# A change to a kernel

A Trainium2 kernel in raw Bass. Each change is traced through the code before it is run; then its result is given, and at the end why.

## The inputs

From the reference program:

~~~python
kernel_name = 'mk_flamingo_gated_d1_seqx_r4_a47b34'
~~~

The reference program's inputs, by name, type and shape:

~~~text
x: float32 [8, 100, 256]
ctx_1024: float32 [8, 361, 256]
g_xattn: float32 [1]
g_ffn: float32 [1]
L0_xattn_wq_w: float32 [256, 256]
L0_xattn_wk_w: float32 [256, 256]
L0_xattn_wv_w: float32 [256, 256]
L0_xattn_dense_w: float32 [256, 256]
L0_xattn_wq_b: float32 [256]
L0_xattn_wk_b: float32 [256]
L0_xattn_wv_b: float32 [256]
L0_xattn_dense_b: float32 [256]
L0_ffn_w1: float32 [1024, 256]
L0_ffn_b1: float32 [1024]
L0_ffn_w2: float32 [256, 1024]
L0_ffn_b2: float32 [256]
~~~

## The kernel

This version passes the check below. Parts that the changes do not touch are left out, as marked.

~~~python
from contextlib import ExitStack
import numpy as np
import concourse.bass as bass
from concourse import mybir
F32 = mybir.dt.float32
BF16 = mybir.dt.bfloat16
I32 = mybir.dt.int32
ALU = mybir.AluOpType
ACT = mybir.ActivationFunctionType
AX_X = mybir.AxisListType.X
NB, LQ, D = 8, 100, 256
LK, NH, DH = 361, 16, 16
F = 1024
P = 128
CH = D // P
FCH = F // P
KEYS = [121, 120, 120]
KOFF = [0, 121, 241]
NC = len(KEYS)
G = 4
UNITS = (NH // G) * NC
KQ = LK + LQ
EPS = 1e-5
SCALE = DH ** -0.5
TWO_ONES = float(np.array([0x3F803F80], np.uint32).view(np.float32)[0])
ROUND = 1.5 * 2.0 ** 23
QMAX = 127.0
TERMS = [(0, 0), (0, 1), (0, 2), (1, 0), (1, 1), (2, 0)]
NT = len(TERMS)
TR = NT * DH
# ... lines 31 to 36 stand in the diff
    ctx = ExitStack()
    with ctx:
        def sb(name, shape, dt=F32):
            return ctx.enter_context(nc.sbuf_tensor(name, shape, dt))
        def pb(name, shape, dt=F32):
            return ctx.enter_context(nc.psum_tensor(name, shape, dt))
        def sem(name):
            return ctx.enter_context(nc.semaphore(name))
        def pair(name):
            return [sem(f"{name}{n}") for n in range(2)]
# ... lines 47 to 53 stand in the diff
        w1_sb = sb("w1_sb", [P, CH, F])
        w2_sb = sb("w2_sb", [P, FCH, D])
# ... lines 56 to 67 stand in the diff
        ident = sb("ident", [P, P])
        identb = sb("identb", [P, P], BF16)
        ones = sb("ones", [P, P])
        bst = sb("bst", [LQ, NB, 6])
        mv = sb("mv", [LQ, NB, 2])
        ve = sb("ve", [LQ, NB])
        rstd = sb("rstd", [LQ, NB])
        nt = sb("nt", [LQ, 3, NB])
        xn = sb("xn", [LQ, D])
        xnT = sb("xnT", [P, CH, LQ])
        kqf = sb("kqf", [P, CH * KQ])
        res = sb("res", [P, CH * KQ])
        parts = sb("parts", [P, 3, CH * KQ], BF16)
        stk_k_flat = sb("stk_k", [TR + MR, RING * NH * LK], BF16)
        stk_k = stk_k_flat[:, :].rearrange("r (o h k) -> r o h k", o=RING, h=NH)
        stk_q = sb("stk_q", [TR + MR, RING, NH, LQ], BF16)
# ... lines 84 to 89 stand in the diff
        rden = sb("rden", [LQ, NH])
        cn = sb("cn", [LQ, D])
        cnT = sb("cnT", [P, CH, LQ])
        wsum = sb("wsum", [P, 2])
        wmean = sb("wmean", [P, 2])
        wscale = sb("wscale", [P, 2])
        wdeq = sb("wdeq", [P, 2])
        wjunk = sb("wjunk", [P, CH * F])
        wt = sb("wt", [P, 2, CH * F])
# ... lines 99 to 112 left out
        q1T = sb("q1T", [P, CH, LQ], BF16)
# ... lines 114 to 118 left out
        q2T = sb("q2T", [P, FCH, LQ], BF16)
        xb2 = sb("xb2", [LQ, 2, D])
        yo = sb("yo", [LQ, 2, D])
        ps_t = pb("ps_t", [P, 2, 512])
# ... lines 123 to 137 stand in the diff
        tanh_done = sem("tanh_done")
# ... lines 139 to 145 stand in the diff
        dve = sem("dve")
        pool = sem("pool")
        xn_ready = sem("xn_ready")
        p0_done = sem("p0_done")
        r1_done = sem("r1_done")
# ... lines 151 to 159 stand in the diff
        pv_done = sem("pv_done")
        raw_done = sem("raw_done")
        full = pair("full")
        free = pair("free")
# ... lines 164 to 171 left out
        y_ready = sem("y_ready")
        K0_AT, XT_AT, K1_AT, Q_AT = 3, 3, 4, 4
# ... lines 174 to 179 stand in the diff
            def __init__(self, n, base):
                self.n, self.base = n, base
                self.kqv = n + 2 < NB
                self.maxs = -1 <= n < NB - 1
                self.attn = 0 <= n < NB
                self.up = 0 <= n - 1 < NB
# ... lines 186 to 193 stand in the diff
            def bank(self, name):
                return (self.base + self.names.index(name)) % 2
            def before(self, name):
                return (self.base + self.names.index(name)) // 2
            def step_before(self):
                return (self.base - 1) % 2, (self.base - 1) // 2 + 1
        STEPS, at = [], 0
# ... lines 201 to 206 left out
        def take(eng, st, name):
            wait(eng, free[st.bank(name)], st.before(name))
            return ps_m[st.bank(name)]
        def given(eng, st, name):
            eng.wait_ge(full[st.bank(name)], st.before(name) + 1)
            return ps_m[st.bank(name)]
        def rows_of(part, of):
            return [t for t, term in enumerate(TERMS) if term[of] == part]
        def wait_stacks(eng, b):
            eng.wait_ge(stacked[b % RING], STACKS * (b // RING + 1))
        block = ctx.enter_context(nc.Block())
        @block.sync
# ... lines 219 to 232 stand in the diff
                    sp.wait_ge(t_full, UNITS * (b - RING + 1))
                for t in rows_of(part, 0):
                    sp.dma_start(stk_k[t:TR:NT, b % RING].rearrange("d h k -> d (h k)"), parts[:, part, 0:CH * LK]
                                 ).then_inc(stacked[b % RING], 16)
                for t in rows_of(part, 1):
                    sp.dma_start(stk_q[t:TR:NT, b % RING].rearrange("d h k -> d (h k)"), parts[:, part, CH * LK:CH * KQ]
                                 ).then_inc(stacked[b % RING], 16)
            def maxima(b, st):
                sp.wait_ge(free[st.bank("mT")], st.before("mT") + 1)
# ... lines 242 to 259 stand in the diff
                    sp.dma_start(out[b - 2], yo[:, b % 2]).then_inc(out_done[b % 2], 16)
            for st in STEPS:
# ... lines 262 to 265 left out
        def _(gp):
            n = [0]
            def link(ins):
# ... lines 269 to 280 stand in the diff
            gp.wait_ge(consts, 2)
            def residue(b, part):
                if part == 1:
                    gp.wait_ge(p0_done, b + 1)
                    nc.gpsimd.tensor_tensor(res[:, :], kqf[:, :], parts[:, 0], ALU.subtract).then_inc(r1_done, 1)
# ... lines 286 to 301 stand in the diff
            def up(b):
                gp.wait_ge(factors, b + 1)
                link(nc.gpsimd.tensor_scalar(xq[:, :], xc[:, :], fq[:, 0:1], ROUND, ALU.mult, ALU.add))
                nc.gpsimd.tensor_scalar(q1[:, :], xq[:, :], 1.0, -ROUND, ALU.mult, ALU.add).then_inc(q1_ready, 1)
            def down(b):
                gp.wait_ge(hq_ready, b + 1)
# ... lines 308 to 330 stand in the diff
        def _(act):
            act.sem_inc(exp_done, 2)
            act.sem_inc(raw_done, 1)
            def k_evict(b, st, c):
                ps = given(act, st, f"K{c}")
                if c == 0:
                    wait(act, r1_done, b)
                nc.scalar.activation(kqf[:, c * LK:(c + 1) * LK], ps[:, 0:LK], ACT.Identity,
                                     bias=col_sb[:, 0, c:c + 1]).then_inc(free[st.bank(f"K{c}")], 1)
            def q_evict(b, st):
                ps = given(act, st, "Q")
                nc.scalar.activation(kqf[:, CH * LK:CH * LK + LQ], ps[:, 0:LQ], ACT.Identity, bias=col_sb[:, 1, 0:1])
                nc.scalar.activation(kqf[:, CH * LK + LQ:CH * KQ], ps[:, LQ:2 * LQ], ACT.Identity,
                                     bias=col_sb[:, 1, 1:2]).then_inc(free[st.bank("Q")], 1)
            def xT_evict(b, st):
                ps = given(act, st, "xT")
                nc.scalar.activation(xnT[:, :, :], ps[:, 0:CH * LQ].rearrange("p (c q) -> p c q", c=CH),
                                     ACT.Copy).then_inc(free[st.bank("xT")], 1)
            def part0(b, st):
                act.wait_ge(free[st.bank("Q")], st.before("Q") + 1)
                act.wait_ge(free[st.bank("K1")], st.before("K1") + 1)
                before = b - 1
                if b != 0:
                    wait_stacks(act, before)
                nc.scalar.activation(parts[:, 0], kqf[:, :], ACT.Copy).then_inc(p0_done, 1)
            def part1(b):
                act.wait_ge(r1_done, b + 1)
                nc.scalar.activation(parts[:, 1], res[:, :], ACT.Copy).then_inc(p1_done, 1)
            def exps(b, u):
                c = u % NC
                act.wait_ge(t_full, UNITS * b + u + 1)
# ... lines 362 to 368 stand in the diff
                ps = given(act, st, "q1T").bitcast(BF16)
                nc.scalar.activation(q1T[:, :, :], ps[:, 0:CH * LQ].rearrange("p (c q) -> p c q", c=CH),
                                     ACT.Copy).then_inc(free[st.bank("q1T")], 1)
# ... lines 372 to 378 left out
            def to_steps(b):
                act.wait_ge(factors, b + 2)
                nc.scalar.activation(hq[:, :], hg[:, :], ACT.Copy, scale=fq[:, 1:2], bias=ROUND).then_inc(hq_ready, 1)
            def q2T_evict(st):
# ... lines 383 to 394 stand in the diff
                        xT_evict(b + 2, st)
                    if st.kqv and u == Q_AT:
# ... lines 397 to 407 left out
                if st.attn:
                    act.wait_ge(pv_done, 3 + UNITS * (b + 1))
                    nc.scalar.activation(raw[:, :, :], ps_o[:, 0:NH // G * LQ].rearrange("p (g q) -> p g q", q=LQ),
                                         ACT.Copy).then_inc(raw_done, 1)
                if st.up:
                    gelu(b - 1, st)
# ... lines 414 to 427 stand in the diff
        @block.vector
        def _(dv):
            n = [0]
            def link(ins, between=None):
                n[0] += 1
                ins.then_inc(dve, 1)
                if between:
                    between()
                dv.wait_ge(dve, n[0])
            V = nc.vector
            def rsqrt(y, v, t0, t1, between=None):
                link(V.tensor_scalar(y.bitcast(I32), v.bitcast(I32), -0.5, float(0x5F3759DF), ALU.mult, ALU.add), between)
                for _ in range(3):
# ... lines 441 to 455 stand in the diff
                V.tensor_scalar(xn[:, :], x_sb[:, b, :],
                                mv[:, b, 0:1], rstd[:, b:b + 1], ALU.subtract, ALU.mult).then_inc(xn_ready, 1)
            def maxes(b, lo, hi):
                for s in range(lo, hi):
                    dv.wait_ge(s_full, NH * b + s + 1)
                    V.reduce_max(mx[:, s:s + 1], ps_s[0:LQ, s % 3, 0:LK], AX_X).then_inc(s_read, 1)
            def minus_max(b):
                dv.wait_ge(s_read, NH * (b + 1))
# ... lines 464 to 478 stand in the diff
                    last = V.tensor_tensor(
                        va[0:KEYS[c], b % 2, c, :, 0:DH],
                        ps[0:KEYS[c], (c % 2) * D:(c % 2) * D + D].rearrange("k (h d) -> k h d", d=DH),
                        bv[0:KEYS[c], :].rearrange("k (h d) -> k h d", d=DH), ALU.add)
                last.then_inc(free[st.bank(name)], 1)
            def normalize(b, st):
                ps = given(dv, st, "rawT")[0:LQ, :].rearrange("q (s e) -> q s e", e=32)
                link(V.reciprocal(rden[:, :], ps[:, :, DH]))
                V.tensor_tensor(cn[:, :].rearrange("q (s d) -> q s d", d=DH), ps[:, :, 0:DH],
# ... lines 488 to 495 stand in the diff
                n[0] += 1
                V.bn_stats(bstf[:, :], x1[:, b % 2]).then_inc(dve, 1)
# ... lines 498 to 513 left out
            def scales(up, down, between):
# ... lines 515 to 519 left out
                V.scalar_tensor_tensor(out=dq[:, o], in0=am[:, o], scalar=1e-5 / QMAX, in1=wdeq[0:LQ, o],
                                       op0=ALU.max, op1=ALU.mult)
                V.scalar_tensor_tensor(out=fq[:, o], in0=inv[:, o], scalar=QMAX * 1e5, in1=rs[:, o],
# ... lines 523 to 528 stand in the diff
            def result(b, st):
                ps = given(dv, st, "y")
                if b >= 2:
                    dv.wait_ge(out_done[b % 2], 16 * (b // 2))
                V.scalar_tensor_tensor(out=yo[:, b % 2], in0=ps[0:LQ, 0:D], scalar=dq[:, 1:2], in1=xb2[:, b % 2],
# ... lines 534 to 541 stand in the diff
                    place[0] += 1
                    if st.up and at_ == 0:
# ... lines 544 to 547 left out
                    elif st.up and at_ == 2:
                        V.reduce_max(big[:, 0:1], xc[:, :], AX_X, apply_absolute_value=True)
                    elif 0 <= at_ - QUIET < early:
# ... lines 551 to 573 stand in the diff
                        maxes(b + 1, done, after)
# ... lines 575 to 580 stand in the diff
                    values(b + 1, st, "V01")
                if st.attn:
# ... lines 583 to 592 left out
                    result(b - 2, st)
                if st.attn:
# ... lines 595 to 607 stand in the diff
        def _(pe):
            MM = nc.tensor.matmul
            pe.sem_inc(pv_done, 3)
            def xT(b, st):
                ps = take(pe, st, "xT")
                pe.wait_ge(xn_ready, b + 1)
                for c in range(CH):
                    last = nc.tensor.transpose(ps[:, c * LQ:(c + 1) * LQ], xn[:, c * P:(c + 1) * P], ident[0:LQ, 0:LQ])
                last.then_inc(full[st.bank("xT")], 1)
# ... lines 617 to 622 stand in the diff
                              start=(c == 0), stop=(c == CH - 1))
# ... lines 624 to 629 stand in the diff
                        last = MM(ps[:, half * LQ:(half + 1) * LQ], w_sb[:, 0, c, half * P:(half + 1) * P],
                                  xnT[:, c, :], start=(c == 0), stop=(c == CH - 1))
                last.then_inc(full[st.bank("Q")], 1)
# ... lines 633 to 638 stand in the diff
                              w_sb[:, 2, c, :], start=(c == 0), stop=(c == CH - 1))
                if k != 0:
                    last.then_inc(full[st.bank(name)], 1)
            def scores_q(b, lo, hi):
                for s in range(lo, hi):
                    if s == 0:
                        wait_stacks(pe, b)
# ... lines 646 to 651 stand in the diff
                nc.tensor.transpose(ps.bitcast(BF16)[0:MR * NH, 0:LQ], nm[:, :, :].rearrange("q m s -> q (m s)"),
# ... lines 653 to 659 stand in the diff
                    s = g * G + j
                    last = MM(ps_t[0:KEYS[c], u % 2, j * LQ:(j + 1) * LQ],
# ... lines 662 to 664 left out
            def mix(b, u, st):
                g, c = u // NC, u % NC
                if u == 0:
# ... lines 668 to 675 stand in the diff
                              pr[0:KEYS[c], u % 3, j * LQ:(j + 1) * LQ], start=(c == 0), stop=(c == NC - 1))
                last.then_inc(pv_done, 1)
# ... lines 678 to 683 left out
            def cnT_(b, st):
                ps = take(pe, st, "cnT")
                pe.wait_ge(free[st.bank("rawT")], st.before("rawT") + 1)
                for c in range(CH):
                    last = nc.tensor.transpose(ps[:, c * LQ:(c + 1) * LQ], cn[:, c * P:(c + 1) * P], ident[0:LQ, 0:LQ])
# ... lines 689 to 694 stand in the diff
                last.then_inc(full[st.bank("dense")], 1)
            def up_T(b, st):
# ... lines 697 to 700 left out
                last.then_inc(full[st.bank("q1T")], 1)
            def up_mm(b, st, half):
                ps = take(pe, st, f"h{half}")
# ... lines 704 to 710 stand in the diff
                last.then_inc(full[st.bank(f"h{half}")], 1)
            def down_T(b, st):
                ps = take(pe, st, "q2T").bitcast(BF16)
                pe.wait_ge(q2_ready, b + 1)
                for c in range(FCH):
                    last = nc.tensor.transpose(ps[:, c * LQ:(c + 1) * LQ], q2[:, c * P:(c + 1) * P], identb[0:LQ, 0:LQ])
# ... lines 717 to 738 stand in the diff
                        mix(b, u - 1, st)
                    if st.up and u == st.place(Q1T_AT):
# ... lines 741 to 750 left out
                if st.attn:
# ... lines 752 to 759 stand in the diff
                    rawT(b, st)
# ... lines 761 to 764 left out
                if st.down:
# ... lines 766 to 779 stand in the diff
def kernel(x, ctx_1024, g_xattn, g_ffn, L0_xattn_wq_w, L0_xattn_wk_w, L0_xattn_wv_w, L0_xattn_dense_w,
# ... lines 781 to 786 left out
    sd = np.array([head_of(s) * DH + d for s in range(NH) for d in range(DH)])
    def columns(w):
        return w.T.reshape(w.shape[1] // P, P, w.shape[0]).transpose(1, 0, 2)
    arrays = {
        "x": a["x"],
        "ctxT": a["ctx_1024"].transpose(0, 2, 1).reshape(NB, CH, P, LK).transpose(0, 2, 1, 3),
        "wT": np.stack([columns(a["L0_xattn_wq_w"][kq]), columns(a["L0_xattn_wk_w"][kq]),
                        columns(a["L0_xattn_wv_w"][sd]), columns(a["L0_xattn_dense_w"][:, sd])], axis=1),
# ... lines 795 to 802 stand in the diff
    ins = [nc.dram_tensor(k, arrays[k].shape, mybir.dt.from_np(arrays[k].dtype), kind="ExternalInput").ap() for k in IN]
# ... lines 804 to 807 left out
~~~

## The check

Each version is built for the chip and then run in the instruction-level simulator with its race detector on. The run must end, and the outputs must be finite and agree with the reference within bounds. A version can fail by a data race, a semaphore race, a deadlock, NaN or inf, wrong values, a read of memory that it has not written, or a refusal by the build. The simulator fills memory that was never written with NaN and refuses most reads of bytes that still belong to an earlier tile. The race detector takes semaphore waits and drains, with what follows from them, as order. Queue order serves between TensorE's matmuls and transposes, except in the row-tile case below; on another engine it does not order a compute instruction's write after an earlier compute instruction's read, whatever the distance. It also counts as data races, when nothing orders them, two engines on one PSUM bank and 32-partition quadrant, reads included; two matmuls from different row tiles of one tiling mode into one bank and quadrant; and two Pool instructions in which different Q7 cores both read or both write the same 16 partitions, the cores being counted from each operand's start partition. A wait on an engine's compute instruction covers its earlier compute instructions. Most reads of SBUF or PSUM bytes last written under another tensor's name are refused, padding included.

## Change 1, to the kernel above

~~~diff
--- before.py
+++ after.py
@@ -31,6 +31,9 @@
 MR = 2
 RING = 3
 STACKS = 16 * 2 * NT
+HALF = NH // 2
+R1 = 3 * D + 2
+WARM = 9
 def head_of(s):
     return (s % 2) * (NH // 2) + s // 2
 def build(nc, x, ctxT, wT, w1T, w2T, cols, rows, out):
@@ -47,7 +50,7 @@
         def ring(name):
             return [sem(f"{name}{n}") for n in range(RING)]
         x_sb = sb("x_sb", [LQ, NB, D])
-        xb = sb("xb", [LQ, NB, D])
+        xb = sb("xb", [LQ, 2, D])
         x1 = sb("x1", [LQ, 2, D])
         ctx_sb = sb("ctx_sb", [P, RING, CH, LK])
         w_sb = sb("w_sb", [P, 4, CH, D])
@@ -56,12 +59,12 @@
         w1q = sb("w1q", [P, CH, F], BF16)
         w2q = sb("w2q", [P, FCH, D], BF16)
         col_sb = sb("col_sb", [P, 2, CH])
-        row_sb = sb("row_sb", [P, 3 * D + F + 2])
+        row_sb = sb("row_sb", [P, R1 + F])
         bv = row_sb[:, 0:D]
         bd = row_sb[:, D:2 * D]
         b2 = row_sb[:, 2 * D:3 * D]
-        b1 = row_sb[:, 3 * D:3 * D + F]
-        gates = row_sb[:, 3 * D + F:3 * D + F + 2]
+        gates = row_sb[:, 3 * D:R1]
+        b1 = row_sb[:, R1:R1 + F]
         tg = sb("tg", [P, 2])
         bdg = sb("bdg", [P, D])
         b2g = sb("b2g", [P, D])
@@ -84,6 +87,8 @@
         mx = sb("mx", [LQ, NH])
         nm = sb("nm", [LQ, MR, NH], BF16)
         nmT = sb("nmT", [MR * NH, LQ], BF16)
+        nmh = sb("nmh", [LQ, 2, MR, HALF], BF16)
+        nmhT = sb("nmhT", [MR * HALF, 2, LQ], BF16)
         va = sb("va", [KEYS[0], 2, NC, NH, 32])
         pr = sb("pr", [KEYS[0], 3, G * LQ])
         raw = sb("raw", [P, NH // G, LQ])
@@ -123,15 +128,16 @@
         ps_s = pb("ps_s", [P, 3, 512])
         ps_o = pb("ps_o", [P, 512])
         ps_m = [pb(f"ps_m{n}", [P, 512]) for n in range(2)]
-        s_x = sem("s_x")
-        s_wqk = sem("s_wqk")
-        s_wvd = sem("s_wvd")
+        s_x = [sem(f"s_x{n}") for n in range(3)]
+        s_wq, s_wk, s_wv, s_wd = sem("s_wq"), sem("s_wk"), sem("s_wv"), sem("s_wd")
         s_col = sem("s_col")
         s_row = sem("s_row")
+        s_b1 = sem("s_b1")
         s_w1 = sem("s_w1")
         s_w2 = sem("s_w2")
         ctx_loaded = ring("ctx_loaded")
         out_done = pair("out_done")
+        ones_made = sem("ones_made")
         ident_made = sem("ident_made")
         consts = sem("consts")
         x_stats = sem("x_stats")
@@ -139,7 +145,6 @@
         bias_gated = sem("bias_gated")
         xb_done = sem("xb_done")
         w_abs = sem("w_abs")
-        w_sum = sem("w_sum")
         w_scaled = sem("w_scaled")
         w_ternary = sem("w_ternary")
         w_bounded = sem("w_bounded")
@@ -151,9 +156,15 @@
         p1_done = sem("p1_done")
         p2_done = sem("p2_done")
         stacked = ring("stacked")
+        k0_part = sem("k0_part")
+        k0_res = sem("k0_res")
+        k0_part1 = sem("k0_part1")
+        k0_part2 = sem("k0_part2")
+        first_max = sem("first_max")
         s_full = sem("s_full")
         s_read = sem("s_read")
         nm_ready = sem("nm_ready")
+        nm0_ready = sem("nm0_ready")
         max_loaded = ring("max_loaded")
         t_full = sem("t_full")
         exp_done = sem("exp_done")
@@ -174,6 +185,7 @@
         P0_AT, STEPS_AT, P1_AT = 5, 5, 8
         Q1T_AT, H0_AT, H1_AT, Q2T_AT, V0_AT, V1_AT = 6, 7, 8, 10, 11, 11
         LATER = 2
+        WABS0_AT, WS0_AT, WABS1_AT, WS1_AT = 8, 10, 1, 4
         HEADS_BY = [0, 0, 0, 1, 3, 3, 5, 7, 10, 10, 10, 13, 16]
         EARLY, QUIET = 3, 3
         class Step:
@@ -186,8 +198,9 @@
                 self.down = 0 <= n - 2 < NB
                 kqv, up, down, maxs, attn = self.kqv, self.up, self.down, self.maxs, self.attn
                 self.names = [name for name, there in [
-                    ("K0", kqv), ("K1", kqv and not attn), ("xT", kqv), ("K1", kqv and attn), ("Q", kqv),
-                    ("q1T", up), ("h0", up), ("h1", up), ("q2T", down), ("mT", maxs), ("V01", maxs),
+                    ("K0", kqv), ("K1", kqv and n == -1), ("xT", kqv), ("K1", kqv and n != -1), ("Q", kqv),
+                    ("ws1", n == 1), ("q1T", up), ("h0", up), ("h1", up), ("q2T", down), ("V01", n == -1),
+                    ("mT0", n == -1), ("ws0", n == 0), ("mT", maxs), ("V01", maxs and n != -1),
                     ("rawT", attn), ("V2", maxs), ("cnT", attn), ("y", down), ("dense", attn)] if there]
             def place(self, unit):
                 return unit if self.maxs else min(unit + LATER, UNITS - 1)
@@ -219,14 +232,30 @@
         def _(sp):
             def load_ctx(b):
                 sp.dma_start(ctx_sb[:, b % RING], ctxT[b]).then_inc(ctx_loaded[b % RING], 16)
-            sp.dma_start(w_sb[:, 1], wT[:, 1]).then_inc(s_wqk, 16)
+            sp.dma_start(x_sb[:, 0], x[0]).then_inc(s_x[0], 16)
+            sp.dma_start(w_sb[:, 1], wT[:, 1]).then_inc(s_wk, 16)
             load_ctx(0)
-            sp.dma_start(x_sb[:, :, :], x.rearrange("b q d -> q b d")).then_inc(s_x, 16)
-            sp.dma_start(col_sb[:, :, :], cols).then_inc(s_col, 16)
-            sp.dma_start(w_sb[:, 0], wT[:, 0]).then_inc(s_wqk, 16)
+            sp.dma_start(w_sb[:, 0], wT[:, 0]).then_inc(s_wq, 16)
+            sp.dma_start(x_sb[:, 1], x[1]).then_inc(s_x[1], 16)
             load_ctx(1)
-            sp.dma_start(w_sb[:, 2:4], wT[:, 2:4]).then_inc(s_wvd, 16)
-            sp.dma_start(row_sb[:, :], rows.partition_broadcast(P)).then_inc(s_row, 16)
+            sp.dma_start(w_sb[:, 2], wT[:, 2]).then_inc(s_wv, 16)
+            def first_stack():
+                def k_rows(part):
+                    for t in rows_of(part, 0):
+                        sp.dma_start(stk_k[t:TR:NT, 0].rearrange("d h k -> d (h k)"), parts[:, part, 0:CH * LK]
+                                     ).then_inc(stacked[0], 16)
+                sp.wait_ge(k0_part, 2)
+                k_rows(0)
+                sp.wait_ge(k0_part1, 2)
+                k_rows(1)
+                sp.wait_ge(k0_part2, 2)
+                k_rows(2)
+                sp.wait_ge(p2_done, 1)
+                for t in rows_of(2, 1):
+                    sp.dma_start(stk_q[t:TR:NT, 0].rearrange("d h k -> d (h k)"), parts[:, 2, CH * LK:CH * KQ]
+                                 ).then_inc(stacked[0], 16)
+                sp.dma_start(row_sb[:, 0:R1], rows[0:R1].partition_broadcast(P)).then_inc(s_row, 16)
+                sp.dma_start(x_sb[:, 2:NB], x[2:NB].rearrange("b q d -> q b d")).then_inc(s_x[2], 16)
             def stack(b, part):
                 sp.wait_ge((p0_done, p1_done, p2_done)[part], b + 1)
                 if part == 0 and b >= RING:
@@ -242,18 +271,24 @@
                 sp.dma_start(stk_q[TR:TR + MR, b % RING], nmT[:, :]).then_inc(max_loaded[b % RING], 16)
             def step(st):
                 b = st.n
-                if 2 <= b + 3 < NB:
-                    if b >= 0:
-                        sp.wait_ge(full[STEPS[b + 1].bank("V2")], STEPS[b + 1].before("V2") + 1)
+                if b == -2:
+                    first_stack()
+                    return
+                if b >= 0 and b + 3 < NB:
+                    sp.wait_ge(full[STEPS[b + 1].bank("V2")], STEPS[b + 1].before("V2") + 1)
                     load_ctx(b + 3)
                 if st.kqv:
                     stack(b + 2, 0)
+                    if b == -1:
+                        load_ctx(2)
                     stack(b + 2, 1)
                     stack(b + 2, 2)
-                if b == -2:
+                if b == -1:
                     sp.dma_start(w1_sb[:, :, :], w1T).then_inc(s_w1, 16)
+                    sp.dma_start(w_sb[:, 3], wT[:, 3]).then_inc(s_wd, 16)
                     sp.dma_start(w2_sb[:, :, :], w2T).then_inc(s_w2, 16)
-                if st.maxs:
+                    sp.dma_start(row_sb[:, R1:R1 + F], rows[R1:R1 + F].partition_broadcast(P)).then_inc(s_b1, 16)
+                if st.maxs and b >= 0:
                     maxima(b + 1, st)
                 if st.down:
                     sp.wait_ge(y_ready, b - 1)
@@ -269,12 +304,13 @@
                 n[0] += 1
                 ins.then_inc(pool, 1)
                 gp.wait_ge(pool, n[0])
+            nc.gpsimd.memset(ones[:, :], 1.0).then_inc(ones_made, 1)
+            gp.wait_ge(ones_made, 1)
             link(nc.gpsimd.memset(ident[:, :], 0.0))
             link(nc.gpsimd.affine_select(out=ident[:, :], in_=ident[:, :], compare_op=ALU.not_equal, fill=1.0,
                                          base=0, pattern=[[-1, P]], channel_multiplier=1))
             nc.gpsimd.tensor_copy(identb[:, :], ident[:, :]).then_inc(ident_made, 1)
-            nc.gpsimd.memset(ones[:, :], 1.0).then_inc(ident_made, 1)
-            gp.wait_ge(ident_made, 2)
+            gp.wait_ge(ident_made, 1)
             nc.gpsimd.memset(stk_k_flat[TR:TR + MR, :].bitcast(F32), TWO_ONES).then_inc(consts, 1)
             gp.wait_ge(consts, 1)
             nc.gpsimd.memset(va[:, :, :, :, DH:32], 1.0).then_inc(consts, 1)
@@ -286,16 +322,21 @@
                 else:
                     gp.wait_ge(p1_done, b + 1)
                     nc.gpsimd.tensor_tensor(parts[:, 2], res[:, :], parts[:, 1], ALU.subtract).then_inc(p2_done, 1)
-            def ternary(last):
-                for k, w, wq in ((0, w1_sb, w1q), (1, w2_sb, w2q)):
-                    w, wq = (a[:, :, :].rearrange("p c f -> p (c f)") for a in (w, wq))
-                    if not last:
-                        gp.wait_ge(w_scaled, 1)
-                        nc.gpsimd.tensor_scalar(wt[:, k], w, wscale[:, k:k + 1], ROUND, ALU.mult, ALU.add
-                                                ).then_inc(w_ternary, 1)
-                    else:
-                        gp.wait_ge(w_bounded, k + 1)
-                        nc.gpsimd.tensor_scalar(wq, wt[:, k], 1.0, -ROUND, ALU.mult, ALU.add).then_inc(w_ternary, 1)
+            def ternary(k, last):
+                w, wq = ((w1_sb, w1q), (w2_sb, w2q))[k]
+                w, wq = (a[:, :, :].rearrange("p c f -> p (c f)") for a in (w, wq))
+                if not last:
+                    gp.wait_ge(w_scaled, k + 1)
+                    nc.gpsimd.tensor_scalar(wt[:, k], w, wscale[:, k:k + 1], ROUND, ALU.mult, ALU.add
+                                            ).then_inc(w_ternary, 1)
+                else:
+                    gp.wait_ge(w_bounded, k + 1)
+                    nc.gpsimd.tensor_scalar(wq, wt[:, k], 1.0, -ROUND, ALU.mult, ALU.add).then_inc(w_ternary, 1)
+            def x_bias(b):
+                if b == 0:
+                    gp.wait_ge(bias_gated, 2)
+                gp.wait_ge(s_x[min(b, 2)], 16)
+                nc.gpsimd.tensor_tensor(xb[:, b % 2], x_sb[:, b], bdg[0:LQ, :], ALU.add).then_inc(xb_done, 1)
             def x1_bias(b):
                 gp.wait_ge(mean_ready, b + 1)
                 nc.gpsimd.tensor_tensor(xb2[:, b % 2], x1[:, b % 2], b2g[0:LQ, :], ALU.add).then_inc(xb2_ready, 1)
@@ -308,23 +349,24 @@
                 nc.gpsimd.tensor_scalar(q2[:, :], hq[:, :], 1.0, -ROUND, ALU.mult, ALU.add).then_inc(q2_ready, 1)
             def step(st):
                 b = st.n
-                if b == 0:
-                    ternary(False)
                 if st.up:
                     x1_bias(b - 1)
+                if 1 <= b <= 2:
+                    ternary(b - 1, True)
+                if st.attn and b != 0:
+                    x_bias(b)
+                if st.up:
                     up(b - 1)
-                if st.kqv:
+                if st.kqv and b != -2:
                     residue(b + 2, 1)
-                if b == 0:
-                    ternary(True)
                 if st.down:
                     down(b - 2)
-                if st.kqv:
+                if st.kqv and b != -2:
                     residue(b + 2, 2)
-                if b == -1:
-                    gp.wait_ge(bias_gated, 1)
-                    nc.gpsimd.tensor_tensor(xb[:, :, :], x_sb[:, :, :], bdg[0:LQ, None, :].to_broadcast([LQ, NB, D]),
-                                            ALU.add).then_inc(xb_done, 1)
+                if b == 0:
+                    x_bias(b)
+                if 0 <= b <= 1:
+                    ternary(b, False)
             for st in STEPS:
                 step(st)
         @block.scalar
@@ -362,7 +404,25 @@
                 act.wait_ge(pv_done, UNITS * b + u + 1)
                 nc.scalar.activation(pr[0:KEYS[c], u % 3, :], ps_t[0:KEYS[c], u % 2, 0:G * LQ], ACT.Exp,
                                      scale=SCALE).then_inc(exp_done, 1)
+            def first_part1(half):
+                act.wait_ge(k0_res, half + 1)
+                at_ = slice(half * LK, (half + 1) * LK)
+                nc.scalar.activation(parts[:, 1, at_], res[:, at_], ACT.Copy).then_inc(k0_part1, 1)
+            def first_q_rows(part):
+                act.wait_ge((p0_done, p1_done)[part], 1)
+                for t in rows_of(part, 1):
+                    act.dma_start(stk_q[t:TR:NT, 0].rearrange("d h k -> d (h k)"), parts[:, part, CH * LK:CH * KQ]
+                                  ).then_inc(stacked[0], 16)
+            def first_maxima(st, half):
+                name = "mT" if half else "mT0"
+                ps = given(act, st, name).bitcast(BF16)
+                nc.scalar.activation(nmhT[:, half, :], ps[0:MR * HALF, 0:LQ], ACT.Copy
+                                     ).then_inc(free[st.bank(name)], 1)
+                act.wait_ge(free[st.bank(name)], st.before(name) + 1)
+                act.dma_start(stk_q[TR:TR + MR, 0, half * HALF:(half + 1) * HALF], nmhT[:, half, :]
+                              ).then_inc(max_loaded[0] if half else first_max, 16)
             def magnitudes(k, w, n):
+                act.wait_ge((s_w1, s_w2)[k], 16)
                 wait(act, w_abs, k)
                 nc.scalar.activation(wjunk[:, 0:n], w, ACT.Abs, accum_out=wsum[:, k:k + 1]).then_inc(w_abs, 1)
             def q1T_evict(st):
@@ -383,12 +443,39 @@
                 ps = given(act, st, "q2T").bitcast(BF16)
                 nc.scalar.activation(q2T[:, :, :], ps[:, 0:FCH * LQ].rearrange("p (c q) -> p c q", c=FCH),
                                      ACT.Copy).then_inc(free[st.bank("q2T")], 1)
+            def first_step(st):
+                k_evict(0, st, 0)
+                xT_evict(0, st)
+                first_part1(0)
+                k_evict(0, st, 1)
+                q_evict(0, st)
+                first_part1(1)
+                first_q_rows(0)
+                first_q_rows(1)
+            def second_step(st):
+                k_evict(1, st, 0)
+                k_evict(1, st, 1)
+                xT_evict(1, st)
+                q_evict(1, st)
+                part0(1, st)
+                part1(1)
+                first_maxima(st, 0)
+                first_maxima(st, 1)
+                act.wait_ge(s_row, 16)
+                nc.scalar.activation(tg[:, :], gates, ACT.Tanh).then_inc(tanh_done, 1)
             def step(st):
                 b = st.n
+                if not (st.attn or st.up or st.down):
+                    (first_step if b == -2 else second_step)(st)
+                    return
                 for u in range(UNITS):
                     if st.attn:
                         exps(b, u)
-                    for half, at_ in enumerate((K0_AT, K1_AT if st.attn else K0_AT)):
+                    if b == 0 and u == WABS0_AT:
+                        magnitudes(0, w1_sb[:, :, :].rearrange("p c f -> p (c f)"), CH * F)
+                    if b == 1 and u == WABS1_AT:
+                        magnitudes(1, w2_sb[:, :, :].rearrange("p c f -> p (c f)"), FCH * D)
+                    for half, at_ in enumerate((K0_AT, K1_AT)):
                         if st.kqv and u == at_:
                             k_evict(b + 2, st, half)
                     if st.kqv and u == XT_AT:
@@ -414,14 +501,9 @@
                     squares(b - 1)
                 if st.down and not st.attn:
                     q2T_evict(st)
-                if b == -2:
-                    act.wait_ge(s_row, 16)
-                    nc.scalar.activation(tg[:, :], gates, ACT.Tanh).then_inc(tanh_done, 1)
-                if b == -1:
-                    act.wait_ge(s_w1, 16)
-                    magnitudes(0, w1_sb[:, :, :].rearrange("p c f -> p (c f)"), CH * F)
-                    act.wait_ge(s_w2, 16)
-                    magnitudes(1, w2_sb[:, :, :].rearrange("p c f -> p (c f)"), FCH * D)
+            act.dma_start(col_sb[:, :, :], cols).then_inc(s_col, 16)
+            act.wait_ge(ones_made, 1)
+            nc.scalar.activation(tg[:, :], ones[:, 0:2], ACT.Exp)
             act.wait_ge(s_col, 16)
             for st in STEPS:
                 step(st)
@@ -441,15 +523,17 @@
                     link(V.scalar_tensor_tensor(out=t0, in0=y, scalar=-0.5, in1=v, op0=ALU.mult, op1=ALU.mult), between)
                     link(V.tensor_tensor(t1, t0, y, ALU.mult), between)
                     link(V.scalar_tensor_tensor(out=y, in0=t1, scalar=1.5, in1=y, op0=ALU.add, op1=ALU.mult), between)
-            dv.wait_ge(s_x, 16)
-            for b in range(NB):
-                V.bn_stats(bst[:, b, :], x_sb[:, b, :]).then_inc(x_stats, 1)
-            for b in range(NB):
-                dv.wait_ge(x_stats, b + 1)
-                last = V.bn_aggr(mv[:, b, :], bst[:, b, :])
-            link(last)
-            link(V.tensor_scalar(ve[:, :], mv[:, :, 1], EPS, None, ALU.add))
-            rsqrt(rstd[:, :], ve[:, :], nt[:, 0, :], nt[:, 1, :])
+            def stats(lo, hi):
+                dv.wait_ge(s_x[min(lo, 2)], 16)
+                for b in range(lo, hi):
+                    V.bn_stats(bst[:, b, :], x_sb[:, b, :]).then_inc(x_stats, 1)
+                for b in range(lo, hi):
+                    dv.wait_ge(x_stats, b + 1)
+                    last = V.bn_aggr(mv[:, b, :], bst[:, b, :])
+                link(last)
+                o = slice(lo, hi)
+                link(V.tensor_scalar(ve[:, o], mv[:, o, 1], EPS, None, ALU.add))
+                rsqrt(rstd[:, o], ve[:, o], nt[:, 0, o], nt[:, 1, o])
             def norm(b):
                 if b != 0:
                     dv.wait_ge(p0_done, b)
@@ -464,15 +548,24 @@
                 link(V.tensor_scalar(nm[:, 0, :], mx[:, :], -1.0, None, ALU.mult))
                 V.scalar_tensor_tensor(out=nm[:, 1, :], in0=mx[:, :], scalar=-1.0, in1=nm[:, 0, :],
                                        op0=ALU.mult, op1=ALU.subtract).then_inc(nm_ready, 1)
+            def first_minus_max(half):
+                dv.wait_ge(s_read, HALF * (half + 1))
+                at_ = slice(half * HALF, (half + 1) * HALF)
+                link(V.tensor_scalar(nmh[:, half, 0, :], mx[:, at_], -1.0, None, ALU.mult))
+                V.scalar_tensor_tensor(out=nmh[:, half, 1, :], in0=mx[:, at_], scalar=-1.0, in1=nmh[:, half, 0, :],
+                                       op0=ALU.mult, op1=ALU.subtract).then_inc(nm_ready if half else nm0_ready, 1)
             def mT_evict(b, st):
                 ps = given(dv, st, "mT")
                 before = b - 1
-                if b != 0:
+                if b >= 2:
                     dv.wait_ge(max_loaded[before % RING], 16 * (before // RING + 1))
                 V.tensor_copy(nmT[:, :], ps.bitcast(BF16)[0:MR * NH, 0:LQ]).then_inc(free[st.bank("mT")], 1)
             def values(b, st, name):
                 ps = given(dv, st, name)
                 chunks = (0, 1) if name == "V01" else (2,)
+                if b == 0:
+                    dv.wait_ge(s_row, 16)
+                    dv.wait_ge(consts, 2)
                 if b >= 2:
                     dv.wait_ge(pv_done, 3 + UNITS * (b - 1))
                 for c in chunks:
@@ -488,8 +581,9 @@
                                 rden[:, :, None].to_broadcast([LQ, NH, DH]), ALU.mult).then_inc(free[st.bank("rawT")], 1)
             def residual(b, st):
                 ps = given(dv, st, "dense")
+                dv.wait_ge(xb_done, b + 1)
                 V.scalar_tensor_tensor(out=x1[:, b % 2], in0=ps[0:LQ, 0:D], scalar=tg[0:LQ, 0:1],
-                                       in1=xb[:, b, :],
+                                       in1=xb[:, b % 2],
                                        op0=ALU.mult, op1=ALU.add).then_inc(free[st.bank("dense")], 1)
                 dv.wait_ge(free[st.bank("dense")], st.before("dense") + 1)
             def up_stats(b, between):
@@ -523,6 +617,8 @@
                                        op0=ALU.min, op1=ALU.mult).then_inc(factors, 1)
             def hidden(st, half):
                 ps = given(dv, st, f"h{half}")
+                if st.n == 1:
+                    dv.wait_ge(s_b1, 16)
                 at_ = slice(half * (F // 2), (half + 1) * (F // 2))
                 V.scalar_tensor_tensor(out=hb[:, at_], in0=ps[0:LQ, :], scalar=dq[:, 0:1], in1=b1[0:LQ, at_],
                                        op0=ALU.mult, op1=ALU.add).then_inc(free[st.bank(f"h{half}")], 1)
@@ -534,8 +630,69 @@
                                        op0=ALU.mult, op1=ALU.add).then_inc(free[st.bank("y")], 1)
                 dv.wait_ge(free[st.bank("y")], st.before("y") + 1)
                 dv.sem_inc(y_ready, 1)
+            def first_split(st):
+                def of(name):
+                    dv.wait_ge(free[st.bank(name)], st.before(name) + 1)
+                k = [slice(half * LK, (half + 1) * LK) for half in range(CH)]
+                q = slice(CH * LK, CH * KQ)
+                for half in range(CH):
+                    of(f"K{half}")
+                    V.tensor_copy(parts[:, 0, k[half]], kqf[:, k[half]]).then_inc(k0_part, 1)
+                    dv.wait_ge(k0_part, half + 1)
+                    V.tensor_tensor(res[:, k[half]], kqf[:, k[half]], parts[:, 0, k[half]], ALU.subtract
+                                    ).then_inc(k0_res, 1)
+                    if half == 0:
+                        dv.wait_ge(k0_part1, 1)
+                        V.tensor_tensor(parts[:, 2, k[0]], res[:, k[0]], parts[:, 1, k[0]], ALU.subtract
+                                        ).then_inc(k0_part2, 1)
+                of("Q")
+                V.tensor_copy(parts[:, 0, q], kqf[:, q]).then_inc(p0_done, 1)
+                dv.wait_ge(p0_done, 1)
+                V.tensor_tensor(res[:, q], kqf[:, q], parts[:, 0, q], ALU.subtract).then_inc(r1_done, 1)
+                dv.wait_ge(r1_done, 1)
+                V.tensor_copy(parts[:, 1, q], res[:, q]).then_inc(p1_done, 1)
+                dv.wait_ge(k0_part1, 2)
+                V.tensor_tensor(parts[:, 2, k[1]], res[:, k[1]], parts[:, 1, k[1]], ALU.subtract
+                                ).then_inc(k0_part2, 1)
+                dv.wait_ge(p1_done, 1)
+                V.tensor_tensor(parts[:, 2, q], res[:, q], parts[:, 1, q], ALU.subtract).then_inc(p2_done, 1)
+            def first_step(st):
+                stats(0, 1)
+                norm(0)
+                first_split(st)
+            def second_step(st):
+                stats(1, 2)
+                norm(1)
+                values(0, st, "V01")
+                maxes(0, 0, HALF)
+                first_minus_max(0)
+                maxes(0, HALF, NH)
+                first_minus_max(1)
+                values(0, st, "V2")
+                stats(2, NB)
+                dv.wait_ge(tanh_done, 1)
+                V.tensor_scalar(bdg[:, :], bd, tg[:, 0:1], None, ALU.mult).then_inc(bias_gated, 1)
+                V.tensor_scalar(b2g[:, :], b2, tg[:, 1:2], None, ALU.mult).then_inc(bias_gated, 1)
+            def weight_scale(k, st):
+                ps = given(dv, st, f"ws{k}")
+                o = slice(k, k + 1)
+                V.tensor_scalar(wmean[:, o], ps[:, 0:1], 1.0 / (F * D), 1e-5, ALU.mult, ALU.max
+                                ).then_inc(free[st.bank(f"ws{k}")], 1)
+                dv.wait_ge(free[st.bank(f"ws{k}")], st.before(f"ws{k}") + 1)
+                if k == 0:
+                    link(V.tensor_copy(wdeq[:, o], wmean[:, o]))
+                else:
+                    link(V.tensor_tensor(wdeq[:, o], wmean[:, o], tg[:, 1:2], ALU.mult))
+                V.reciprocal(wscale[:, o], wmean[:, o]).then_inc(w_scaled, 1)
+            def bounded(k):
+                dv.wait_ge(w_ternary, 2 * k + 1)
+                V.tensor_scalar(wt[:, k], wt[:, k], ROUND + 1.0, ROUND - 1.0, ALU.min, ALU.max
+                                ).then_inc(w_bounded, 1)
             def step(st):
                 b, place = st.n, [0]
+                if not (st.attn or st.up or st.down):
+                    (first_step if b == -2 else second_step)(st)
+                    return
                 early = EARLY if st.maxs and (st.up or st.down) else 0
                 def between():
                     at_ = place[0]
@@ -551,23 +708,16 @@
                         maxes(b + 1, at_ - QUIET, at_ - QUIET + 1)
                 if st.kqv and not st.up:
                     norm(b + 2)
-                if b == -1:
-                    dv.wait_ge(s_row, 16)
-                    dv.wait_ge(consts, 2)
-                    dv.wait_ge(tanh_done, 1)
-                    V.tensor_scalar(bdg[:, :], bd, tg[:, 0:1], None, ALU.mult).then_inc(bias_gated, 1)
-                    V.tensor_scalar(b2g[:, :], b2, tg[:, 1:2], None, ALU.mult).then_inc(bias_gated, 1)
-                if b == 0:
-                    for k in range(2):
-                        dv.wait_ge(w_ternary, k + 1)
-                        V.tensor_scalar(wt[:, k], wt[:, k], ROUND + 1.0, ROUND - 1.0, ALU.min, ALU.max
-                                        ).then_inc(w_bounded, 1)
                 if st.down:
                     down_stats(b - 2, st.up)
                 if st.up:
                     up_stats(b - 1, between)
+                if 1 <= b <= 2:
+                    bounded(b - 1)
                 if st.up or st.down:
                     scales(st.up, st.down, between)
+                if b == 1:
+                    weight_scale(1, st)
                 done = early
                 for job, after in (("h0", HEADS_BY[H0_AT + 1]), ("h1", HEADS_BY[H1_AT + 1]), ("", NH)):
                     if st.maxs:
@@ -575,6 +725,8 @@
                     done = after
                     if job in st.names:
                         hidden(st, int(job[1]))
+                    if job == "h1" and b == 0:
+                        weight_scale(0, st)
                 if st.maxs:
                     minus_max(b + 1)
                     mT_evict(b + 1, st)
@@ -595,13 +747,6 @@
                     residual(b, st)
                 if st.down and not st.attn:
                     result(b - 2, st)
-                if b == -1:
-                    dv.wait_ge(w_sum, 1)
-                    link(V.tensor_scalar(wmean[:, :], ps_o[:, 0:2], 1.0 / (F * D), 1e-5, ALU.mult, ALU.max))
-                    link(V.tensor_copy(wdeq[:, 0:1], wmean[:, 0:1]))
-                    link(V.tensor_tensor(wdeq[:, 1:2], wmean[:, 1:2], tg[:, 1:2], ALU.mult))
-                    V.reciprocal(wscale[:, :], wmean[:, :]).then_inc(w_scaled, 1)
-                    dv.wait_ge(xb_done, 1)
             for st in STEPS:
                 step(st)
         @block.tensor
@@ -617,6 +762,8 @@
             def keys(b, st, half):
                 ps = take(pe, st, f"K{half}")
                 if half == 0:
+                    if b == 0:
+                        pe.wait_ge(s_wk, 16)
                     pe.wait_ge(ctx_loaded[b % RING], 16 * (b // RING + 1))
                 for c in range(CH):
                     last = MM(ps[:, 0:LK], w_sb[:, 1, c, half * P:(half + 1) * P], ctx_sb[:, b % RING, c, :],
@@ -624,6 +771,8 @@
                 last.then_inc(full[st.bank(f"K{half}")], 1)
             def queries(b, st):
                 ps = take(pe, st, "Q")
+                if b == 0:
+                    pe.wait_ge(s_wq, 16)
                 pe.wait_ge(free[st.bank("xT")], st.before("xT") + 1)
                 for half in range(CH):
                     for c in range(CH):
@@ -633,6 +782,8 @@
             def values(b, st, k):
                 name = "V2" if k == 2 else "V01"
                 ps = take(pe, st, name) if k != 1 else ps_m[st.bank(name)]
+                if b == 0 and k == 0:
+                    pe.wait_ge(s_wv, 16)
                 at_ = (k % 2) * D
                 for c in range(CH):
                     last = MM(ps[0:KEYS[k], at_:at_ + D], ctx_sb[:, b % RING, c, KOFF[k]:KOFF[k] + KEYS[k]],
@@ -646,6 +797,16 @@
                     wait(pe, s_read, NH * b + max(s - 2, 0))
                     MM(ps_s[0:LQ, s % 3, 0:LK], stk_q[0:TR, b % RING, s, :], stk_k[0:TR, b % RING, s, :],
                        start=True, stop=True).then_inc(s_full, 1)
+            def first_mT(st, half):
+                name = "mT" if half else "mT0"
+                ps = take(pe, st, name)
+                pe.wait_ge(nm_ready if half else nm0_ready, 1)
+                nc.tensor.transpose(ps.bitcast(BF16)[0:MR * HALF, 0:LQ], nmh[:, half].rearrange("q m s -> q (m s)"),
+                                    identb[0:LQ, 0:LQ]).then_inc(full[st.bank(name)], 1)
+            def weight_sum(k, st):
+                ps = take(pe, st, f"ws{k}")
+                pe.wait_ge(w_abs, k + 1)
+                MM(ps[:, 0:1], ones[:, :], wsum[:, k:k + 1], start=True, stop=True).then_inc(full[st.bank(f"ws{k}")], 1)
             def mT(b, st):
                 ps = take(pe, st, "mT")
                 pe.wait_ge(nm_ready, b + 1)
@@ -653,7 +814,9 @@
                                     identb[0:LQ, 0:LQ]).then_inc(full[st.bank("mT")], 1)
             def scores_k(b, u):
                 g, c = u // NC, u % NC
-                if u == 0:
+                if u == 0 and b == 0:
+                    pe.wait_ge(first_max, 16)
+                elif u == (UNITS // 2 if b == 0 else 0):
                     pe.wait_ge(max_loaded[b % RING], 16 * (b // RING + 1))
                 pe.wait_ge(exp_done, UNITS * b + u + 1)
                 for j in range(G):
@@ -668,8 +831,6 @@
                     pe.wait_ge(raw_done, b + 1)
                     bank, count = st.step_before()
                     pe.wait_ge(free[bank], count)
-                    if b == 0:
-                        pe.wait_ge(w_scaled, 1)
                 pe.wait_ge(exp_done, 2 + UNITS * b + u + 1)
                 for j in range(G):
                     last = MM(ps_o[32 * j:32 * j + 32, g * LQ:(g + 1) * LQ], va[0:KEYS[c], b % 2, c, g * G + j, :],
@@ -689,6 +850,8 @@
                 last.then_inc(full[st.bank("cnT")], 1)
             def dense(b, st):
                 ps = take(pe, st, "dense")
+                if b == 0:
+                    pe.wait_ge(s_wd, 16)
                 pe.wait_ge(free[st.bank("cnT")], st.before("cnT") + 1)
                 for c in range(CH):
                     last = MM(ps[0:LQ, 0:D], cnT[:, c, :], w_sb[:, 3, c, :], start=(c == 0), stop=(c == CH - 1))
@@ -704,7 +867,7 @@
                 if half == 0:
                     pe.wait_ge(free[st.bank("q1T")], st.before("q1T") + 1)
                     if b == 0:
-                        pe.wait_ge(w_ternary, 4)
+                        pe.wait_ge(w_ternary, 2)
                 for c in range(CH):
                     last = MM(ps[0:LQ, :], q1T[:, c, :], w1q[:, c, half * (F // 2):(half + 1) * (F // 2)],
                               start=(c == 0), stop=(c == CH - 1))
@@ -717,22 +880,51 @@
                 last.then_inc(full[st.bank("q2T")], 1)
             def down_mm(st):
                 ps = take(pe, st, "y")
+                if st.n == 2:
+                    pe.wait_ge(w_ternary, 4)
                 pe.wait_ge(free[st.bank("q2T")], st.before("q2T") + 1)
                 for c in range(FCH):
                     last = MM(ps[0:LQ, 0:D], q2T[:, c, :], w2q[:, c, :], start=(c == 0), stop=(c == FCH - 1))
                 last.then_inc(full[st.bank("y")], 1)
+            def first_step(st):
+                for _ in range(WARM):
+                    MM(ps_t[:, 0, 0:P], ones[:, :], ones[:, :], start=True, stop=True)
+                pe.wait_ge(ident_made, 1)
+                keys(0, st, 0)
+                xT(0, st)
+                keys(0, st, 1)
+                queries(0, st)
+            def second_step(st):
+                keys(1, st, 0)
+                keys(1, st, 1)
+                xT(1, st)
+                queries(1, st)
+                values(0, st, 0)
+                values(0, st, 1)
+                scores_q(0, 0, HALF + 2)
+                first_mT(st, 0)
+                scores_q(0, HALF + 2, NH)
+                first_mT(st, 1)
+                values(0, st, 2)
             def step(st):
                 b = st.n
+                if not (st.attn or st.up or st.down):
+                    (first_step if b == -2 else second_step)(st)
+                    return
                 for u in range(UNITS):
                     if st.attn:
                         scores_k(b, u)
-                    for half, at_ in enumerate((K0_AT, K1_AT if st.attn else K0_AT)):
+                    for half, at_ in enumerate((K0_AT, K1_AT)):
                         if st.kqv and u == at_:
                             keys(b + 2, st, half)
                     if st.kqv and u == XT_AT:
                         xT(b + 2, st)
                     if st.kqv and u == Q_AT:
                         queries(b + 2, st)
+                    if b == 1 and u == WS1_AT:
+                        weight_sum(1, st)
+                    if b == 0 and u == WS0_AT:
+                        weight_sum(0, st)
                     if st.maxs and st.attn:
                         scores_q(b + 1, HEADS_BY[u], HEADS_BY[u + 1])
                     if st.attn and u > 0:
@@ -752,8 +944,6 @@
                     mix(b, UNITS - 1, st)
                 if st.maxs and V1_AT == UNITS:
                     values(b + 1, st, 1)
-                if st.maxs and not st.attn:
-                    scores_q(b + 1, 0, NH)
                 if st.maxs:
                     mT(b + 1, st)
                 if st.attn:
@@ -766,14 +956,7 @@
                     down_mm(st)
                 if st.attn:
                     dense(b, st)
-                if b == -2:
-                    pe.wait_ge(s_wvd, 16)
-                if b == -1:
-                    pe.wait_ge(consts, 2)
-                    pe.wait_ge(w_abs, 2)
-                    MM(ps_o[:, 0:2], ones[:, :], wsum[:, :], start=True, stop=True).then_inc(w_sum, 1)
-            pe.wait_ge(ident_made, 2)
-            pe.wait_ge(s_wqk, 32)
+            pe.wait_ge(ones_made, 1)
             for st in STEPS:
                 step(st)
 IN = ["x", "ctxT", "wT", "w1T", "w2T", "cols", "rows"]
@@ -795,8 +978,8 @@
         "w1T": columns(a["L0_ffn_w1"]),
         "w2T": columns(a["L0_ffn_w2"]),
         "cols": np.stack([a["L0_xattn_wk_b"][kq].reshape(CH, P).T, a["L0_xattn_wq_b"][kq].reshape(CH, P).T], axis=1),
-        "rows": np.concatenate([a["L0_xattn_wv_b"][sd], a["L0_xattn_dense_b"], a["L0_ffn_b2"], a["L0_ffn_b1"],
-                                a["g_xattn"], a["g_ffn"]]),
+        "rows": np.concatenate([a["L0_xattn_wv_b"][sd], a["L0_xattn_dense_b"], a["L0_ffn_b2"], a["g_xattn"],
+                                a["g_ffn"], a["L0_ffn_b1"]]),
     }
     arrays = {k: np.ascontiguousarray(v) for k, v in arrays.items()}
     nc = bacc.Bacc("TRN2", target_bir_lowering=False, num_devices=1)
~~~

### Trace

**Step 1. The hunks in order.**
- Constants HALF=8, R1=770, WARM=9. `xb` drops to 2 slots. `row_sb` is reordered, with gates before b1. `nmh` and `nmhT` are new.
- Semaphores: `s_x` splits into three, the w loads into four. `s_b1`, `ones_made`, `k0_*`, `first_max` and `nm0_ready` are added, `w_sum` goes.
- `names`: `ws0`, `ws1` and `mT0` are added, and the n=-1 order changes.
- SP: new load order, `first_stack`, `load_ctx(2)` inside step -1, later weight loads.
- Pool: ones first, `ternary(k, last)` spread over steps 0 to 2, `x_bias` per batch.
- ACT: first and second steps, `first_maxima`, `magnitudes` at units 8 and 1, a dummy Exp into `tg`.
- DVE: `stats`, `first_split`, `first_minus_max`, `weight_scale`, `bounded`.
- PE: per-weight waits, warm-up matmuls, `first_mT`, `weight_sum`, new waits in `scores_k`. The waits on consts and on `w_scaled` are removed.
- Host: order of `rows`.

**Step 2. Bank positions.** n=-2 gives K0 0, xT 1, K1 2, Q 3. PE runs keys, xT, keys, queries; ACT evicts in that order. n=-1 gives K0 4, K1 5, xT 6, Q 7, V01 8, mT0 9, mT 10, V2 11, as `second_step` issues them. mT0 takes bank 1 with `before` 4, and positions 1, 3, 5, 7 give four frees. mT takes bank 0 with 5, the fifth being V01. n=0 (base 12): K0 12, xT 13, K1 14, Q 15, ws0 16, mT 17, V01 18, rawT 19, V2 20, cnT 21, dense 22. n=1 (base 23): Q 26, ws1 27, q1T 28, h0 29, h1 30, mT 31. If V01 is issued before mT, they hold opposite banks, so either order counts right.

**Step 3. Does `first_split` cycle with ACT?** DVE waits for `free` K0, copies parts 0, waits `k0_part` 1, and writes `res` with `k0_res` 1. ACT, after `xT_evict`, passes `k0_res` 1 and gives `k0_part1` 1; DVE takes that for parts 2. xT needs `xn_ready` 1, which `norm(0)` gave earlier. ACT then evicts K1 and Q; DVE passes K1 and gives `k0_res` 2. No wait points backward.

**Step 4. Does `stacked[0]` reach 192?** K rows: 3+2+1 DMAs. Q rows: ACT sends 3 and 2, SP sends 1. Twelve times 16 is 192 = STACKS, and every wait asks for all of it. Each source is behind `k0_part` 2, `k0_part1` 2, `k0_part2` 2, `p0_done`, `p1_done` or `p2_done`.

**Step 5. Can batch 1 overwrite batch 0?** `k_evict(1, st, 0)` waits `r1_done` 1, DVE's last read of `kqf`, and that covers its earlier reads. `part0(1)` waits 192; the last SP DMA is behind `p2_done`, hence behind every DVE read of parts and `res`. Pool writes `res` only after `p0_done` 2, which follows. `r1_done`, `p1_done` and `p2_done` change incrementing engine only behind that chain. `norm(1)` waits `p0_done` 1, behind Q's eviction, so the transposes of `xn` are over.

**Step 6. Half maxima.** `scores_q(0, 0, 10)` needs at most `s_read` 7, and DVE delivers 8. `first_mT` 0 waits `nm0_ready`. The transposed rows are m*8+s, which matches `stk_q[TR:TR + MR, 0, half * HALF:...]` as [2,8,100]. ACT waits for its own eviction before issuing the DMA. Units 0 to 5 use heads 0 to 7 behind `first_max`; unit 6 waits `max_loaded[0]` 16. Batch 3 later expects 32, and one DMA was counted for batch 0. `mx` is rewritten in n=0 only after `given` V2, which PE issues after waiting on `nm_ready`.

**Step 7. The removed consts wait.** Who orders the `stk_k` ones before `scores_k`? DVE `values(0, st, "V01")` waits `consts` 2 before producing `nm0_ready`; PE waits on that in `first_mT`, before `scores_k`. The same wait covers the ones in `va`, and `mix` waits for V2's free. `ident` is behind `pe.wait_ge(ident_made, 1)`. Each w slice has its wait at first use, `s_wv` and `s_wd` included.

**Step 8. `tg` is written twice by ACT.** The dummy Exp carries no increment. `part0(1)` waits on ACT's own Q and K1 evictions, later than the Exp, and a wait on an engine's compute instruction covers its earlier compute instructions. Tanh comes after. Ordered. The Exp input is behind `ones_made`.

**Step 9. ws0 in step 0.** ACT `magnitudes(0)` at u=8 waits `s_w1`, issued in SP's step -1. PE at u=10 takes bank 0 at count 8 (K1 freed) and waits `w_abs` 1. DVE reaches `weight_scale(0)` after heads 0 to 9, which PE issued by u=7. V01 needs bank 0 at 9, given by `weight_scale`. Heads 10 to 12 need `s_read` at most 10 within the batch. No cycle.

**Step 10. ws1 and the ternary chain in step 1.** Pool: t0 first pass (1) at the end of step 0, `x1_bias(0)`, t0 last pass (2), `x_bias(1)`, `up(0)`, and t1 first pass (3) at the end. DVE: `up_stats`, `bounded(0)` waiting 1, `scales`, `weight_scale(1)`. PE at u=4 takes ws1 in bank 1 at 13 (K1 at 25 freed by ACT at u=4) and waits `w_abs` 2 from ACT u=1. Before u=5 PE needs at most `s_read` 34, and three early maxima give 35; head 6 at u=6 needs 36, after `weight_scale(1)`, which needs only u=4. `up_mm` waits 2, `bounded(1)` waits 3, `down_mm` waits 4. The counts follow one Pool chain. `wdeq` column 1 is written in step 1, before the down path in step 2. The body lines of `scales` that choose `o` are left out.

**Step 11. `xb` with two slots.** `x_bias(2)` overwrites slot 0, read by `residual(0)`. Pool waited `mean_ready` 2 in `x1_bias(1)`, which DVE gives for batch 1, after `residual(0)`. The same holds for b=7. The reader waits `xb_done` b+1. `x_bias(0)` precedes the Pool wait on `w_scaled`, so `residual(0)` is not held by it.

**Step 12. Loads and statistics.** `load_ctx(2)` fills empty slot 2; `load_ctx(3)` waits V2 of n=-1, the last reader of slot 0. `stats(2, NB)` waits `s_x[2]`, issued after `p2_done` with nothing depending on DVE's later work. `rows` on the host matches bv, bd, b2, gates, b1. b1 is read behind `s_b1`.

**Step 13. Warm-up, Pool and space.** Nine fp32 matmuls write `ps_t[:, 0, 0:128]`, one bank, 128 rows; later writers are PE's own, and ACT reads only after `t_full`. Pool's memset from partition 96 stands between waits on `ident_made` and `consts`. `xb` shrinks by 6 KiB while the new tiles take 464 bytes.

**Step 14. Weighing.** No fault was met. The riskiest new access is `scores_k(0, 0)` reading the Pool-written `stk_k` rows without its own consts wait, closed by `dv.wait_ge(consts, 2)` in `values` ahead of `nm0_ready`. Some uncertainty remains in the left-out bodies. The forecast is a pass.

Verdict before the run: it passes the check (chance of passing: 87 in 100).

### Result

The version passed the check. It also gave the right result on a Trainium2 chip.

## Why change 1 passed

A near version deadlocked:

~~~text
DeadlockException: Deadlock detected!
simulate(): machine quiescent with 17 timeline(s) still parked — deadlock:
  core 0 I-1202: parked on SemWait { wait: SyncWait { sync_type: semaphore, id: 155, ant_name: Some("full1"), wait_mode: sem_ge_imm, wait_value: Some(15), wait_reg: None }, receive_overhead_ns: 11 }
  core 0 I-122: parked on SemWait { wait: SyncWait { sync_type: semaphore, id: 133, ant_name: Some("p1_done"), wait_mode: sem_ge_imm, wait_value: Some(4), wait_reg: None }, receive_overhead_ns: 0 }
[cut]
~~~

From that version to this one:

~~~diff
--- before.py
+++ after.py
@@ -717,4 +717,6 @@
                 if st.up or st.down:
                     scales(st.up, st.down, between)
+                if b == 1:
+                    weight_scale(1, st)
                 done = early
                 for job, after in (("h0", HEADS_BY[H0_AT + 1]), ("h1", HEADS_BY[H1_AT + 1]), ("", NH)):
@@ -724,6 +726,6 @@
                     if job in st.names:
                         hidden(st, int(job[1]))
-                    if job == "h1" and 0 <= b <= 1:
-                        weight_scale(b, st)
+                    if job == "h1" and b == 0:
+                        weight_scale(0, st)
                 if st.maxs:
                     minus_max(b + 1)
~~~

It could most easily have broken at `ws1` in step 1. Positions there are Q 26, ws1 27, q1T 28, h0 29, so ws1 and h0 both use bank 1. `take` for h0 waits for `free` 14, and only the eviction in `weight_scale(1, st)` supplies the fourteenth. This version places

`if b == 1:` / `weight_scale(1, st)`

before the loop over `h0` and `h1`. DVE therefore frees ws1, which PE issued at u=4, before it waits for h0.

In the near version `weight_scale(b, st)` ran only at job `h1`, after `hidden` for h0. DVE then waited in `given` for h0, that is `full` of bank 1 at 14+1=15, while PE at u=7 waited for the free that DVE had not yet given. The message prints exactly `full1` with `wait_value: Some(15)`. It does not print PE's wait, so that half is derived from the code. The `p1_done` 4 wait belongs to batch 3 and is likely a follow-on.

Step 0 may keep the late place: ws0 is 16 and there is no h0 or h1. The next user of its bank is V01 at 18, taken at u=11, and DVE needs only heads 0 to 9 first.

The deciding rule comes from the code: a bank's users must be evicted in `names` order.

The trace in hindsight. The forecast was right. Step 10 comes nearest: it places `weight_scale(1)` behind u=4 only and ahead of the later heads. It never tests the h0 allocation, position 29 on ws1's bank, which is the link the near version broke. Its "at most s_read 34" is a bound that fits u=5; before u=5 the heads need 32. Steps 2, 9, 11 and 13 recount correctly: bases 4, 12 and 23, 6 KiB off `xb`, 464 bytes added. Step 10's three early maxima rest on the left-out bodies around `between`, and step 14 owns that doubt; the pass settles it for the simulator, and the chip gave the right result too.

To carry over. When a new matmul result joins a rotation of two PSUM banks, find the next user of its bank and check that the evicting engine frees the new entry before it waits for that user.
